# A change to a kernel

A Trainium2 kernel in Tile for eight cores. Each change is traced through the code before it is run; then its result is given, and at the end why.

## The inputs

From the reference program:

~~~python
kernel_name = 'mk_prb_d1_jaxref_r8_c0c512'
~~~

The reference program's inputs, by name, type and shape, before any split over the cores:

~~~text
L0_attn_hidden_states: bfloat16 [2, 512, 512]
L0_attn_qkv_w: bfloat16 [12288, 512]
L0_attn_out_w: bfloat16 [512, 4096]
L0_attn_gate_w: bfloat16 [4096, 512]
L0_attn_norm_w: bfloat16 [4096]
L0_ffn_W_base: bfloat16 [512, 512]
L0_ffn_b_base: bfloat16 [512]
L0_ffn_W_router: bfloat16 [8, 512]
L0_ffn_A: bfloat16 [8, 16, 512]
L0_ffn_B: bfloat16 [8, 512, 16]
~~~

## The kernel

This version passes the check below.

~~~python
import ml_dtypes
import numpy as np
from contextlib import ExitStack
import concourse.bass as bass
from concourse import mybir
F32 = mybir.dt.float32
BF16 = mybir.dt.bfloat16
AF = mybir.ActivationFunctionType
ALU = mybir.AluOpType
GROUPS = [list(range(8))]
ALL = ("core_a", "core_b", "hbm")
PIECES = [
    (0, (0, 1, 2, 3), 0, 512),
    (1, (0,), 0, 512),
    (1, (1,), 0, 512),
    (1, (2,), 0, 512),
    (1, (3,), 0, 256),
    (1, (3,), 256, 512),
]
ZP = [(0, (0, 1, 2, 3)), (1, (0, 1)), (1, (2, 3))]
def input_shard_spec():
    return {
        "L0_attn_qkv_w": (ALL, None),
        "L0_attn_gate_w": (ALL, None),
        "L0_attn_out_w": (None, ALL),
        "L0_attn_norm_w": (ALL,),
    }
def _slopes():
    h = np.arange(32, dtype=np.float64) + 1.0
    base = 1.0 / 2.0 ** (8.0 / 32)
    factor = 1.0 - 1 / (31 + 1e-05) + 1e-05
    return (base**h) * factor
def _decay_table():
    d = np.arange(256)[None, :] - np.arange(128)[:, None]
    e = np.exp(-_slopes()[None, :, None] * np.maximum(d, 0)[:, None, :]) * (d >= 0)[:, None, :]
    e = np.concatenate([e, e[:, :, 0:128]], axis=2)
    e = e.reshape(128, 8, 4, 384).transpose(1, 0, 2, 3)
    return np.ascontiguousarray(e).astype(ml_dtypes.bfloat16)
def _chunk_table():
    sl = _slopes().reshape(8, 1, 4, 1)
    qd = np.exp(-sl * (np.arange(256) + 1.0))
    qd = np.broadcast_to(qd, (8, 128, 4, 256)).reshape(8, 128, 1024)
    m = 128 * np.arange(2)[None, None, :, None] + np.arange(128)[None, :, None, None]
    kd = np.exp(-sl.reshape(8, 1, 1, 4) * (255.0 - m)).reshape(8, 128, 8)
    return np.concatenate([qd, kd], axis=2).astype(ml_dtypes.bfloat16)
def kernel(tc, ins, outs):
    nc = tc.nc
    x = ins["L0_attn_hidden_states"]
    qkv_w, gate_w = ins["L0_attn_qkv_w"], ins["L0_attn_gate_w"]
    out_w, norm_w = ins["L0_attn_out_w"], ins["L0_attn_norm_w"]
    W_base, b_base = ins["L0_ffn_W_base"], ins["L0_ffn_b_base"]
    W_router, A, B = ins["L0_ffn_W_router"], ins["L0_ffn_A"], ins["L0_ffn_B"]
    out = outs[0]
    decay_dram = nc.inline_tensor(_decay_table(), name="decay")
    chunk_dram = nc.inline_tensor(_chunk_table(), name="chunk")
    rp = np.arange(128) % 16
    sel_np = np.zeros((128, 2, 32), ml_dtypes.bfloat16)
    sel_np[np.arange(128), 0, rp] = 1.0
    sel_np[np.arange(128), 1, 16 + rp] = 1.0
    sel_dram = nc.inline_tensor(sel_np.reshape(128, 64), name="selmat")
    with ExitStack() as ctx:
        cst = ctx.enter_context(tc.tile_pool(name="cst", bufs=1))
        wk = ctx.enter_context(tc.tile_pool(name="wk", bufs=2))
        ps = ctx.enter_context(
            tc.tile_pool(name="ps", bufs=2, space=bass.MemoryType.PSUM)
        )
        ctx.enter_context(tc.manual_schedule())
        BUFS = {"proj": 3, "sc": 2, "at": 2, "misc": 1}
        def psum(shape, dt, tag, name):
            return ps.tile(shape, dt, name=name, tag=tag, bufs=BUFS[tag])
        xt = [cst.tile([128, 512], BF16, name=f"xt{i}") for i in range(4)]
        xt2 = [cst.tile([128, 2, 512], BF16, name=f"xu{i}") for i in range(2)]
        wqk = [cst.tile([128, 4, 256], BF16, name=f"wqk{h}") for h in range(4)]
        wvT = cst.tile([128, 4, 4, 128], BF16, name="wvT")
        gT = cst.tile([128, 4, 512], BF16, name="gT")
        owT = cst.tile([128, 4, 512], BF16, name="owT")
        wbT = cst.tile([128, 4, 512], BF16, name="wbT")
        AT = cst.tile([128, 4, 128], BF16, name="AT")
        T = cst.tile([128, 4, 384], BF16, name="T")
        QK = cst.tile([128, 1032], BF16, name="QK")
        nc.sync.dma_start(out=xt[0][:], in_=x[0, 0:128, :])
        tiny = cst.tile([128, 1], F32, name="tiny")
        warm = cst.tile([128, 512], BF16, name="warm")
        nc.vector.memset(tiny[:], 0.0)
        nc.vector.memset(warm[:], 1.0)
        for j in range(1, 4):
            nc.scalar.dma_start(out=xt[j][:], in_=x[0, 128 * j : 128 * j + 128, :])
        nc.scalar.activation(tiny[:], tiny[:], AF.Silu)
        for h in range(4):
            nc.sync.dma_start_transpose(wqk[h][:], qkv_w[384 * h : 384 * h + 256, :])
        for i in range(2):
            nc.sync.dma_start(
                out=xt2[i][:],
                in_=x[1, 256 * i : 256 * i + 256, :].rearrange("(t p) c -> p t c", p=128),
            )
        pid = nc.sync.partition_id()
        nc.sync.dma_start(
            out=T[:], in_=decay_dram[bass.ds(pid, 1)].rearrange("o p h c -> (o p) h c")
        )
        for h in range(4):
            r = 384 * h + 256
            nc.sync.dma_start_transpose(wvT[:, :, h, :], qkv_w[r : r + 128, :])
        nc.sync.dma_start(
            out=QK[:], in_=chunk_dram[bass.ds(pid, 1)].rearrange("o p c -> (o p) c")
        )
        nc.sync.dma_start_transpose(gT[:], gate_w[:, :])
        xo = cst.tile([128, 512], BF16, name="xo")
        sel = cst.tile([128, 2, 32], BF16, name="sel")
        self32 = cst.tile([128, 2, 32], F32, name="self32")
        nw = cst.tile([128, 4], BF16, name="nw")
        bb = cst.tile([128, 512], BF16, name="bb")
        wr = cst.tile([8, 512], BF16, name="wr")
        bn = cst.tile([128, 4, 8, 16], BF16, name="bn")
        BT = cst.tile([128, 4, 128], BF16, name="BT")
        with nc.allow_non_contiguous_dma(reason="small"):
            nc.sync.dma_start(out=nw[:], in_=norm_w[:].rearrange("(h p) -> p h", p=128))
        def own_loads():
            for b in range(2):
                nc.sync.dma_start(
                    out=xo[64 * b : 64 * b + 64, :],
                    in_=x[b].rearrange("(j s p) c -> s j p c", j=4, s=8)[
                        bass.ds(pid, 1)
                    ].rearrange("s j p c -> (s j) p c"),
                )
            with nc.allow_non_contiguous_dma(reason="small"):
                for ob in range(4):
                    nc.sync.dma_start(
                        out=bn[:, ob],
                        in_=B[:, 128 * ob : 128 * ob + 128, :].rearrange("e p r -> p e r"),
                    )
        def late_loads():
            nc.sync.dma_start(out=wr[:], in_=W_router[:, :])
            nc.sync.dma_start(
                out=sel[:], in_=sel_dram[:, :].rearrange("p (a m) -> p a m", a=2)
            )
            with nc.allow_non_contiguous_dma(reason="small"):
                nc.sync.dma_start(
                    out=bb[:],
                    in_=b_base[:].rearrange("(o c) -> o c", o=1).broadcast_to([128, 512]),
                )
            nc.sync.dma_start_transpose(AT[:], A[:, :, :].rearrange("e r d -> (e r) d"))
            nc.sync.dma_start_transpose(wbT[:], W_base[:, :])
            nc.sync.dma_start_transpose(BT[:], bn[:].rearrange("p o e r -> p (o e r)"))
        ident = cst.tile([128, 128], BF16, name="ident")
        nc.gpsimd.affine_select(
            out=ident[:], in_=warm[:, 0:128], pattern=[[-1, 128]],
            compare_op=ALU.is_equal, fill=0.0, base=0, channel_multiplier=1,
        )
        mhalf = cst.tile([128, 1], F32, name="mhalf")
        nc.vector.memset(mhalf[:], -0.5)
        pwm = psum([128, 512], F32, "misc", "pwarm")
        NW = 8
        for i in range(NW):
            nc.tensor.matmul(
                pwm[:], warm[:, 0:128], warm[:], start=(i == 0), stop=(i == NW - 1)
            )
        xnT = [cst.tile([128, 4, 512], BF16, name=f"xnT{b}") for b in range(2)]
        xoT = cst.tile([128, 4, 128], BF16, name="xoT")
        def ln_stats(t):
            st = wk.tile([128, 6], F32, name="st", bufs=9)
            mv = wk.tile([128, 2], F32, name="mv", bufs=9)
            rs = wk.tile([128, 1], F32, name="rs", bufs=9)
            ve = wk.tile([128, 1], F32, name="ve", bufs=9)
            nc.vector.bn_stats(st[:], t)
            nc.vector.bn_aggr(mv[:], st[:])
            nc.gpsimd.tensor_scalar(ve[:], mv[:, 1:2], 1e-5, None, op0=ALU.add)
            nc.gpsimd.tensor_tensor(rs[:], ve[:], mhalf[:], op=ALU.pow)
            return mv, rs
        def ln_norm(t, mr):
            mv, rs = mr
            xn = wk.tile([128, 512], BF16, name="xn", bufs=9)
            nc.vector.tensor_scalar(
                xn[:], t, mv[:, 0:1], rs[:], op0=ALU.subtract, op1=ALU.mult
            )
            return xn
        def transp(xn, dest):
            pt = psum([128, 4, 128], BF16, "at", "pt")
            for k in range(4):
                nc.tensor.transpose(pt[:, k], xn[:, 128 * k : 128 * k + 128], ident[:])
            nc.scalar.copy(dest, pt[:])
        q, k_, v, s_ = {}, {}, {}, {}
        tg = [cst.tile([128, 4, 512], F32, name=f"tg{b}") for b in range(2)]
        def proj_T(b, lhs, dest, func, scale):
            p = psum([128, 512], F32, "proj", "pp")
            for k in range(4):
                nc.tensor.matmul(
                    p[:], lhs(k), xnT[b][:, k], start=(k == 0), stop=(k == 3)
                )
            nc.scalar.activation(dest, p[:], func, scale=scale)
        def proj_v(b, j):
            p = psum([128, 512], F32, "proj", "pv")
            for k in range(4):
                nc.tensor.matmul(
                    p[:], xnT[b][:, k, 128 * j : 128 * j + 128],
                    wvT[:, k].rearrange("p h c -> p (h c)"),
                    start=(k == 0), stop=(k == 3),
                )
            r = cst.tile([128, 4, 128], BF16, name=f"v{b}{j}")
            nc.scalar.activation(r[:].rearrange("p h c -> p (h c)"), p[:], AF.Silu)
            v[b, j] = r
        def proj_1(b, h, d, o):
            r = cst.tile([128, 512], BF16, name=f"qk{o}_{b}{h}")
            proj_T(b, lambda k: wqk[h][:, k, o : o + 128], r[:], AF.Silu, 1.0)
            d[b, h] = r
        def proj_qk(b, h):
            proj_1(b, h, q, 0)
            proj_1(b, h, k_, 128)
        def proj_g(b, h):
            proj_T(
                b, lambda k: gT[:, k, 128 * h : 128 * h + 128], tg[b][:, h], AF.Tanh, 0.5
            )
        def score(b, h, *chunks):
            for c in chunks:
                p = psum([128, 384], F32, "sc", "psc")
                t = 256 * c
                nc.tensor.matmul(
                    p[:, 0:256], k_[b, h][:, t : t + 128], q[b, h][:, t : t + 256],
                    start=True, stop=True,
                )
                nc.tensor.matmul(
                    p[:, 256:384], k_[b, h][:, t + 128 : t + 256],
                    q[b, h][:, t + 128 : t + 256], start=True, stop=True,
                )
                s = wk.tile([128, 384], BF16, name=f"s{c}", tag=f"s{c}", bufs=8)
                nc.vector.tensor_tensor(s[:], p[:], T[:, h], op=ALU.mult)
                s_[b, c, h] = s
        kt, vd, qd, KV = {}, {}, {}, {}
        def k_tok(b, h):
            kt[b, h] = cst.tile([128, 2, 128], BF16, name=f"kt{b}{h}")
            nc.sync.dma_start_transpose(kt[b, h][:], k_[b, h][:, 0:256])
        def q_dec(b, h):
            qd[b, h] = cst.tile([128, 256], BF16, name=f"qd{b}{h}")
            nc.gpsimd.tensor_tensor(
                qd[b, h][:], q[b, h][:, 256:512], QK[:, 256 * h : 256 * h + 256], op=ALU.mult
            )
        def v_dec(b, j):
            vd[b, j] = cst.tile([128, 4, 128], BF16, name=f"vd{b}{j}")
            nc.gpsimd.tensor_tensor(
                vd[b, j][:], v[b, j][:],
                QK[:, 1024 + 4 * j : 1028 + 4 * j]
                .rearrange("p (h o) -> p h o", o=1)
                .broadcast_to([128, 4, 128]),
                op=ALU.mult,
            )
        def state(b):
            p = psum([128, 4, 128], F32, "at", "pkv")
            for h in range(4):
                for j in range(2):
                    nc.tensor.matmul(
                        p[:, h], kt[b, h][:, j], vd[b, j][:, h], start=(j == 0), stop=(j == 1)
                    )
            KV[b] = cst.tile([128, 4, 128], BF16, name=f"KV{b}")
            nc.scalar.copy(KV[b][:], p[:])
        y, sq, pa_ = {}, {}, {}
        def av(b, i, tag="at", hs=(0, 1, 2, 3)):
            n = len(hs)
            pa = psum([128, n, 128], F32, tag, "pa")
            for h in hs:
                c = i // 2
                ops = [(v[b, 2 * c][:, h], s_[b, c, h][:, 128 * (i % 2) : 128 * (i % 2) + 128])]
                if i % 2:
                    ops.append((v[b, i][:, h], s_[b, c, h][:, 256:384]))
                if c:
                    r = 128 * (i % 2)
                    ops.append((KV[b][:, h], qd[b, h][:, r : r + 128]))
                for m, (lt, rh) in enumerate(ops):
                    nc.tensor.matmul(
                        pa[:, h - hs[0]], lt, rh, start=(m == 0), stop=(m == len(ops) - 1)
                    )
            if hs[0] == 0:
                y[b, i] = wk.tile([128, 4, 128], BF16, name="y", bufs=4)
                sq[b, i] = wk.tile([128, 4, 128], BF16, name="sq", bufs=4)
            hr = slice(hs[0], hs[0] + n)
            nc.vector.scalar_tensor_tensor(
                y[b, i][:, hr], tg[b][:, hr, 128 * i : 128 * i + 128], 1.0, pa[:],
                op0=ALU.add, op1=ALU.mult,
            )
            pa_[b, i, hs[0]] = pa, hr
        pq_ = {}
        def square(b, i, h0=0):
            pa, hr = pa_[b, i, h0]
            nc.scalar.activation(sq[b, i][:, hr], pa[:], AF.Square)
        def ssq(b, i):
            if i == 0:
                pq_[b] = psum([128, 4], F32, "misc", "pq")
            for h in range(4):
                nc.tensor.matmul(
                    pq_[b][:, i : i + 1], sq[b, i][:, h], warm[:, 0:1],
                    start=(h == 0), stop=(h == 3),
                )
        ow2 = cst.tile([128, 4, 512], BF16, name="ow2")
        nwf = cst.tile([128, 4], F32, name="nwf")
        def prep_ow():
            nc.vector.tensor_scalar(nwf[:], nw[:], 32.0, None, op0=ALU.mult)
            for h in range(4):
                nc.vector.tensor_scalar(
                    ow2[:, h], owT[:, h], nwf[:, h : h + 1], None, op0=ALU.mult
                )
        NE = range(len(PIECES))
        SH = [[128, len(js), hi - lo] for _, js, lo, hi in PIECES]
        po = [cst.tile(SH[e], BF16, name=f"po{e}") for e in NE]
        rc = [cst.tile(SH[e], BF16, name=f"rc{e}") for e in NE]
        ev = [cst.tile(SH[e], BF16, name=f"ev{e}") for e in NE]
        zs = [cst.tile([128, len(js)], F32, name=f"zs{z}") for z, (_, js) in enumerate(ZP)]
        zr = [cst.tile([128, len(js)], F32, name=f"zr{z}") for z, (_, js) in enumerate(ZP)]
        def outproj(b, j, c0=0, c1=512, tag="proj", eng="act"):
            for e, (pb, js, lo, hi) in enumerate(PIECES):
                if pb == b and j in js and lo <= c0 and c1 <= hi:
                    break
            p = psum([128, c1 - c0], F32, tag, "po")
            for h in range(4):
                nc.tensor.matmul(
                    p[:], y[b, j][:, h], ow2[:, h, c0:c1], start=(h == 0), stop=(h == 3)
                )
            dst = po[e][:, js.index(j), c0 - lo : c1 - lo]
            if eng == "act":
                nc.scalar.copy(dst, p[:])
            else:
                nc.vector.tensor_copy(dst, p[:])
        base = cst.tile([128, 512], F32, name="base")
        F = {}
        def ffn_a():
            wrT = wk.tile([128, 4, 8], BF16, name="wrT")
            p = psum([128, 4, 8], BF16, "proj", "pwr")
            for k in range(4):
                nc.tensor.transpose(p[:, k], wr[:, 128 * k : 128 * k + 128], ident[:8, :8])
            nc.vector.tensor_copy(wrT[:], p[:])
            F["wrT"] = wrT
        def ffn_b():
            ph = psum([128, 136], F32, "proj", "phl")
            for k in range(4):
                nc.tensor.matmul(
                    ph[:, 128:136], xoT[:, k], F["wrT"][:, k], start=(k == 0), stop=(k == 3)
                )
            for k in range(4):
                nc.tensor.matmul(ph[:, 0:128], xoT[:, k], AT[:, k], start=(k == 0), stop=(k == 3))
            lg = wk.tile([128, 8], F32, name="lg")
            hh = wk.tile([128, 128], F32, name="hh")
            nc.vector.tensor_copy(lg[:], ph[:, 128:136])
            nc.vector.tensor_copy(hh[:], ph[:, 0:128])
            mx = wk.tile([128, 8], F32, name="mx")
            ix = wk.tile([128, 8], mybir.dt.uint32, name="ix")
            nc.vector.max(out=mx[:], in_=lg[:])
            nc.vector.max_index(out=ix[:], in_max=mx[:], in_values=lg[:])
            ixf = wk.tile([128, 2], F32, name="ixf")
            nc.vector.tensor_copy(ixf[:], ix[:, 0:2])
            df = wk.tile([128, 1], F32, name="df")
            nc.vector.tensor_tensor(df[:], mx[:, 0:1], mx[:, 1:2], op=ALU.subtract)
            th = wk.tile([128, 1], F32, name="th")
            nc.scalar.activation(th[:], df[:], AF.Tanh, scale=0.5)
            io8 = wk.tile([128, 8], F32, name="io8")
            nc.gpsimd.iota(
                io8[:], pattern=[[1, 8]], base=0, channel_multiplier=0,
                allow_small_or_imprecise_dtypes=True,
            )
            xb = wk.tile([128, 512], F32, name="xb")
            nc.gpsimd.tensor_tensor(xb[:], xo[:], bb[:], op=ALU.add)
            F.update(th=th, io8=io8, xb=xb, hh=hh, ixf=ixf)
        def ffn_c():
            w12 = wk.tile([128, 2], F32, name="w12")
            nc.vector.tensor_scalar(w12[:, 0:1], F["th"][:], 1.0, None, op0=ALU.add)
            nc.vector.tensor_scalar(
                w12[:, 1:2], F["th"][:], -1.0, 1.0, op0=ALU.mult, op1=ALU.add
            )
            cb = wk.tile([128, 2, 8], F32, name="cb")
            for i in range(2):
                nc.vector.tensor_scalar(
                    cb[:, i], F["io8"][:], F["ixf"][:, i : i + 1], w12[:, i : i + 1],
                    op0=ALU.is_equal, op1=ALU.mult,
                )
            cmb = wk.tile([128, 8], F32, name="cmb")
            nc.vector.tensor_tensor(cmb[:], cb[:, 0], cb[:, 1], op=ALU.add)
            hw = wk.tile([128, 8, 16], BF16, name="hw")
            nc.vector.tensor_tensor(
                hw[:], F["hh"][:].rearrange("p (e r) -> p e r", e=8),
                cmb[:].rearrange("p (e o) -> p e o", o=1).broadcast_to([128, 8, 16]),
                op=ALU.mult,
            )
            F["hw"] = hw
        def ffn_d():
            pw = psum([128, 128], BF16, "proj", "pw")
            nc.tensor.transpose(pw[:], F["hw"][:].rearrange("p e r -> p (e r)"), ident[:])
            hwT = wk.tile([128, 128], BF16, name="hwT")
            nc.vector.tensor_copy(hwT[:], pw[:])
            pf = psum([128, 512], F32, "proj", "pf")
            for k in range(4):
                nc.tensor.matmul(pf[:], xoT[:, k], wbT[:, k], start=(k == 0), stop=False)
            nc.tensor.matmul(pf[:], hwT[:], BT[:].rearrange("p o c -> p (o c)"), start=False, stop=True)
            nc.vector.tensor_tensor(base[:], pf[:], F["xb"][:], op=ALU.add)
        rr = [cst.tile([128, 1], F32, name=f"rr{b}") for b in range(2)]
        def z_send(z):
            b, js = ZP[z]
            nc.vector.tensor_copy(zs[z][:], pq_[b][:, js[0] : js[-1] + 1])
            s = SEMS.pop(0)
            inc = cc.remote_dma_broadcast_einops(
                zr[z][:], zs[z][:], remote_sem=s,
                rearrange="R (S p) j -> S (R p) j", sizes={"p": 16},
            )
            cc.wait_inc(s, inc, acquire=[zr[z][:]])
        def z_finish(z, tag="sc"):
            b, js = ZP[z]
            pz = psum([128, 1], F32, tag, "pz")
            for g in range(js[0] // 2, js[-1] // 2 + 1):
                o = slice(64 * b + 32 * g, 64 * b + 32 * g + 32)
                for a in range(2):
                    i = 2 * g + a - js[0]
                    nc.tensor.matmul(
                        pz[o, :], self32[:, a], zr[z][:, i : i + 1],
                        start=(a == 0), stop=(a == 1),
                    )
            o = slice(64 * b + 16 * js[0], 64 * b + 16 * js[-1] + 16)
            ms = wk.tile([128, 1], F32, name="ms")
            nc.vector.tensor_scalar(ms[o, :], pz[o, :], 4096 * 1e-5, None, op0=ALU.add)
            nc.gpsimd.tensor_tensor(rr[b][o, :], ms[o, :], mhalf[o, :], op=ALU.pow)
        def a2a(e):
            s = SEMS.pop(0)
            inc = cc.remote_dma_broadcast_einops(
                rc[e][:], po[e][:], remote_sem=s,
                rearrange="R (S p) j c -> S (R p) j c", sizes={"p": 16},
            )
            cc.wait_inc(s, inc, acquire=[rc[e][:]])
        res = [cst.tile([128, SH[e][2]], BF16, name=f"res{e}") for e in NE]
        def reduce(e, tag="sc"):
            b, js, c0, c1 = PIECES[e]
            lo, hi = 64 * b + 32 * (js[0] // 2), 64 * b + 32 * (js[-1] // 2) + 32
            pr = psum([128, c1 - c0], F32, tag, "pr")
            for g in range(2):
                o = slice(64 * b + 32 * g, 64 * b + 32 * g + 32)
                use = [j for j in js if j // 2 == g]
                for n, j in enumerate(use):
                    nc.tensor.matmul(
                        pr[o, :], sel[:, j % 2], rc[e][:, js.index(j)],
                        start=(n == 0), stop=(n == len(use) - 1),
                    )
            o = slice(lo, hi)
            nc.vector.scalar_tensor_tensor(
                res[e][o, :], pr[o, :], rr[b][o, 0:1], base[o, c0:c1],
                op0=ALU.mult, op1=ALU.add,
            )
        def gather(e):
            b, js, c0, c1 = PIECES[e]
            r0 = 64 * b + 16 * js[0]
            s = SEMS.pop(0)
            inc = cc.remote_dma_broadcast_einops(
                ev[e][:], res[e][r0 : r0 + 16 * len(js), :], remote_sem=s,
                repeat="R (j p) c -> S (R p) j c", sizes={"p": 16},
            )
            cc.wait_inc(s, inc, acquire=[ev[e][:]])
            nc.sync.dma_start(
                out=out[b, 128 * js[0] : 128 * js[-1] + 128, c0:c1].rearrange(
                    "(j q) c -> q j c", q=128
                ),
                in_=ev[e][:],
            )
        pqk = {}
        pqk[0, 0] = psum([128, 512], F32, "proj", "pp")
        pqk[0, 128] = psum([128, 512], F32, "proj", "pp")
        pqk[1, 0] = psum([128, 512], F32, "proj", "pp")
        pqk[1, 128] = psum([128, 512], F32, "sc", "pp2")
        def qk_tile(j):
            c = slice(128 * j, 128 * j + 128)
            for (h, o), p in pqk.items():
                for k in range(4):
                    nc.tensor.matmul(
                        p[:, c], wqk[h][:, k, o : o + 128], xnT[0][:, k, c],
                        start=(k == 0), stop=(k == 3),
                    )
        mr = {}
        mr[0] = ln_stats(xt[0][:])
        mr[1] = ln_stats(xt[1][:])
        transp(ln_norm(xt[0][:], mr[0]), xnT[0][:, :, 0:128])
        mr[2] = ln_stats(xt[2][:])
        transp(ln_norm(xt[1][:], mr[1]), xnT[0][:, :, 128:256])
        qk_tile(0)
        mr[3] = ln_stats(xt[3][:])
        transp(ln_norm(xt[2][:], mr[2]), xnT[0][:, :, 256:384])
        qk_tile(1)
        transp(ln_norm(xt[3][:], mr[3]), xnT[0][:, :, 384:512])
        qk_tile(2)
        qk_tile(3)
        for (h, o), p in pqk.items():
            r = cst.tile([128, 512], BF16, name=f"qk{o}_0{h}")
            nc.scalar.activation(r[:], p[:], AF.Silu)
            (q if o == 0 else k_)[0, h] = r
        XB = [xt2[0][:, 0], xt2[0][:, 1], xt2[1][:, 0], xt2[1][:, 1]]
        m = [ln_stats(t) for t in XB]
        for i in range(4):
            nc.sync.dma_start_transpose(
                xnT[1][:, :, 128 * i : 128 * i + 128], ln_norm(XB[i], m[i])[:]
            )
        nc.sync.dma_start_transpose(owT[:], out_w[:, :])
        for h in range(2):
            k_tok(0, h)
            q_dec(0, h)
        proj_1(0, 2, q, 0)
        q_dec(0, 2)
        proj_1(0, 2, k_, 128)
        k_tok(0, 2)
        score(0, 0, 0, 1)
        proj_1(0, 3, q, 0)
        q_dec(0, 3)
        proj_1(0, 3, k_, 128)
        k_tok(0, 3)
        own_loads()
        late_loads()
        score(0, 1, 0, 1)
        proj_v(0, 0)
        v_dec(0, 0)
        score(0, 2, 0)
        proj_v(0, 1)
        v_dec(0, 1)
        score(0, 2, 1)
        proj_v(0, 2)
        score(0, 3, 0, 1)
        proj_v(0, 3)
        for h in range(4):
            proj_g(0, h)
        mo = ln_stats(xo[:])
        prep_ow()
        proj_1(1, 0, k_, 128)
        state(0)
        k_tok(1, 0)
        av(0, 0)
        av(0, 1)
        nc.sync.dma_start_transpose(xoT[:], ln_norm(xo[:], mo)[:])
        proj_1(1, 1, k_, 128)
        k_tok(1, 1)
        square(0, 0)
        square(0, 1)
        outproj(0, 0)
        proj_1(1, 2, k_, 128)
        k_tok(1, 2)
        ssq(0, 0)
        av(0, 2)
        outproj(0, 1)
        square(0, 2)
        av(0, 3)
        ssq(0, 1)
        proj_1(1, 3, k_, 128)
        k_tok(1, 3)
        square(0, 3)
        ssq(0, 2)
        outproj(0, 2)
        proj_1(1, 0, q, 0)
        q_dec(1, 0)
        ssq(0, 3)
        outproj(0, 3)
        proj_1(1, 1, q, 0)
        q_dec(1, 1)
        score(1, 0, 0, 1)
        seen = cst.tile([1, 8], BF16, name="seen")
        for i, t in enumerate((wbT, BT, xoT, AT, owT, xnT[1], kt[0, 3], kt[1, 3])):
            nc.gpsimd.tensor_copy(seen[:, i : i + 1], t[0:1, 0, 0:1])
        nc.vector.tensor_copy(self32[:], sel[:])
        with tc.collective(
            replica_groups=GROUPS,
            shared_outs=[t[:] for t in rc + ev + zr],
            sems=len(ZP) + 2 * len(PIECES),
        ) as cc:
            SEMS = list(cc.sems)
            z_send(0)
            a2a(0)
            proj_1(1, 2, q, 0)
            q_dec(1, 2)
            score(1, 1, 0, 1)
            ffn_a()
            proj_1(1, 3, q, 0)
            q_dec(1, 3)
            ffn_b()
            score(1, 2, 0, 1)
            proj_v(1, 0)
            v_dec(1, 0)
            score(1, 3, 0, 1)
            z_finish(0, "misc")
            ffn_c()
            proj_v(1, 1)
            v_dec(1, 1)
            proj_g(1, 0)
            ffn_d()
            proj_g(1, 1)
            state(1)
            reduce(0)
            gather(0)
            proj_g(1, 2)
            proj_g(1, 3)
            av(1, 0)
            av(1, 1)
            square(1, 0)
            square(1, 1)
            proj_v(1, 2)
            outproj(1, 0)
            ssq(1, 0)
            ssq(1, 1)
            z_send(1)
            a2a(1)
            proj_v(1, 3)
            z_finish(1)
            outproj(1, 1)
            a2a(2)
            reduce(1)
            gather(1)
            av(1, 2)
            square(1, 2)
            av(1, 3, "sc", (0, 1))
            square(1, 3, 0)
            av(1, 3, "sc", (2, 3))
            square(1, 3, 2)
            reduce(2, "at")
            gather(2)
            outproj(1, 2, 0, 256)
            outproj(1, 2, 256, 512)
            ssq(1, 2)
            ssq(1, 3)
            z_send(2)
            a2a(3)
            outproj(1, 3, 0, 256)
            a2a(4)
            outproj(1, 3, 256, 512)
            a2a(5)
            z_finish(2, "at")
            for e in (3, 4, 5):
                reduce(e)
                gather(e)
~~~

## The check

Each version is built for the chip and then run in the instruction-level simulator with its race detector on. The run must end, and the outputs must be finite and agree with the reference within bounds. A version can fail by a data race, a semaphore race, a deadlock, NaN or inf, wrong values, a read of memory that it has not written, or a refusal by the build. The simulator fills memory that was never written with NaN and refuses most reads of bytes that still belong to an earlier tile. Tile gives a tile its slot at its first write; tiles of one tag take their slots in the order in which the code first writes them, while other ready work may be reordered; a deadlock over slots is found when the kernel is built.

## Change 1, to the kernel above

~~~diff
--- before.py
+++ after.py
@@ -70,8 +70,7 @@
             return ps.tile(shape, dt, name=name, tag=tag, bufs=BUFS[tag])
         xt = [cst.tile([128, 512], BF16, name=f"xt{i}") for i in range(4)]
         xt2 = [cst.tile([128, 2, 512], BF16, name=f"xu{i}") for i in range(2)]
-        wqk = [cst.tile([128, 4, 256], BF16, name=f"wqk{h}") for h in range(4)]
-        wvT = cst.tile([128, 4, 4, 128], BF16, name="wvT")
+        W = cst.tile([128, 4, 4, 384], BF16, name="W")
         gT = cst.tile([128, 4, 512], BF16, name="gT")
         owT = cst.tile([128, 4, 512], BF16, name="owT")
         wbT = cst.tile([128, 4, 512], BF16, name="wbT")
@@ -87,7 +86,8 @@
             nc.scalar.dma_start(out=xt[j][:], in_=x[0, 128 * j : 128 * j + 128, :])
         nc.scalar.activation(tiny[:], tiny[:], AF.Silu)
         for h in range(4):
-            nc.sync.dma_start_transpose(wqk[h][:], qkv_w[384 * h : 384 * h + 256, :])
+            n = 256 if h < 2 else 384
+            nc.sync.dma_start_transpose(W[:, :, h, 0:n], qkv_w[384 * h : 384 * h + n, :])
         for i in range(2):
             nc.sync.dma_start(
                 out=xt2[i][:],
@@ -97,9 +97,9 @@
         nc.sync.dma_start(
             out=T[:], in_=decay_dram[bass.ds(pid, 1)].rearrange("o p h c -> (o p) h c")
         )
-        for h in range(4):
+        for h in range(2):
             r = 384 * h + 256
-            nc.sync.dma_start_transpose(wvT[:, :, h, :], qkv_w[r : r + 128, :])
+            nc.sync.dma_start_transpose(W[:, :, h, 256:384], qkv_w[r : r + 128, :])
         nc.sync.dma_start(
             out=QK[:], in_=chunk_dram[bass.ds(pid, 1)].rearrange("o p c -> (o p) c")
         )
@@ -122,9 +122,10 @@
                         bass.ds(pid, 1)
                     ].rearrange("s j p c -> (s j) p c"),
                 )
+        def bn_loads():
             with nc.allow_non_contiguous_dma(reason="small"):
                 for ob in range(4):
-                    nc.sync.dma_start(
+                    nc.gpsimd.dma_start(
                         out=bn[:, ob],
                         in_=B[:, 128 * ob : 128 * ob + 128, :].rearrange("e p r -> p e r"),
                     )
@@ -178,7 +179,7 @@
             for k in range(4):
                 nc.tensor.transpose(pt[:, k], xn[:, 128 * k : 128 * k + 128], ident[:])
             nc.scalar.copy(dest, pt[:])
-        q, k_, v, s_ = {}, {}, {}, {}
+        q, v, s_ = {}, {}, {}
         tg = [cst.tile([128, 4, 512], F32, name=f"tg{b}") for b in range(2)]
         def proj_T(b, lhs, dest, func, scale):
             p = psum([128, 512], F32, "proj", "pp")
@@ -188,23 +189,42 @@
                 )
             nc.scalar.activation(dest, p[:], func, scale=scale)
         def proj_v(b, j):
-            p = psum([128, 512], F32, "proj", "pv")
+            p = psum([128, 4, 128], F32, "proj", "pv")
             for k in range(4):
                 nc.tensor.matmul(
                     p[:], xnT[b][:, k, 128 * j : 128 * j + 128],
-                    wvT[:, k].rearrange("p h c -> p (h c)"),
+                    W[:, k, :, 256:384],
                     start=(k == 0), stop=(k == 3),
                 )
             r = cst.tile([128, 4, 128], BF16, name=f"v{b}{j}")
-            nc.scalar.activation(r[:].rearrange("p h c -> p (h c)"), p[:], AF.Silu)
+            nc.scalar.activation(r[:], p[:], AF.Silu)
             v[b, j] = r
-        def proj_1(b, h, d, o):
-            r = cst.tile([128, 512], BF16, name=f"qk{o}_{b}{h}")
-            proj_T(b, lambda k: wqk[h][:, k, o : o + 128], r[:], AF.Silu, 1.0)
-            d[b, h] = r
-        def proj_qk(b, h):
-            proj_1(b, h, q, 0)
-            proj_1(b, h, k_, 128)
+        KT = {
+            (b, i): cst.tile([128, 2, 2, 256], BF16, name=f"K{b}{i}")
+            for b in range(2) for i in range(2)
+        }
+        def kk(b, h, t):
+            return KT[b, h // 2][:, t // 256, h % 2, t % 256 : t % 256 + 128]
+        def silu_qk(b, h, o, p):
+            if o == 0:
+                q[b, h] = cst.tile([128, 512], BF16, name=f"q{b}{h}")
+                nc.scalar.activation(q[b, h][:], p[:], AF.Silu)
+            else:
+                nc.scalar.activation(
+                    KT[b, h // 2][:, :, h % 2], p[:].rearrange("p (a c) -> p a c", a=2), AF.Silu
+                )
+        def proj_qk(b, h, o):
+            p = psum([128, 512], F32, "proj", "pp")
+            for k in range(4):
+                nc.tensor.matmul(
+                    p[:], W[:, k, h, o : o + 128], xnT[b][:, k], start=(k == 0), stop=(k == 3)
+                )
+            silu_qk(b, h, o, p)
+        def proj_q(b, h):
+            proj_qk(b, h, 0)
+            q_dec(b, h)
+        def proj_k(b, h):
+            proj_qk(b, h, 128)
         def proj_g(b, h):
             proj_T(
                 b, lambda k: gT[:, k, 128 * h : 128 * h + 128], tg[b][:, h], AF.Tanh, 0.5
@@ -214,20 +234,22 @@
                 p = psum([128, 384], F32, "sc", "psc")
                 t = 256 * c
                 nc.tensor.matmul(
-                    p[:, 0:256], k_[b, h][:, t : t + 128], q[b, h][:, t : t + 256],
+                    p[:, 0:256], kk(b, h, t), q[b, h][:, t : t + 256],
                     start=True, stop=True,
                 )
                 nc.tensor.matmul(
-                    p[:, 256:384], k_[b, h][:, t + 128 : t + 256],
+                    p[:, 256:384], kk(b, h, t + 128),
                     q[b, h][:, t + 128 : t + 256], start=True, stop=True,
                 )
                 s = wk.tile([128, 384], BF16, name=f"s{c}", tag=f"s{c}", bufs=8)
                 nc.vector.tensor_tensor(s[:], p[:], T[:, h], op=ALU.mult)
                 s_[b, c, h] = s
         kt, vd, qd, KV = {}, {}, {}, {}
-        def k_tok(b, h):
-            kt[b, h] = cst.tile([128, 2, 128], BF16, name=f"kt{b}{h}")
-            nc.sync.dma_start_transpose(kt[b, h][:], k_[b, h][:, 0:256])
+        def k_tok(b, i):
+            kt[b, i] = cst.tile([128, 4, 128], BF16, name=f"kt{b}{i}")
+            nc.sync.dma_start_transpose(
+                kt[b, i][:], KT[b, i][:, 0].rearrange("p h c -> p (h c)")
+            )
         def q_dec(b, h):
             qd[b, h] = cst.tile([128, 256], BF16, name=f"qd{b}{h}")
             nc.gpsimd.tensor_tensor(
@@ -243,11 +265,11 @@
                 op=ALU.mult,
             )
         def state(b):
-            p = psum([128, 4, 128], F32, "at", "pkv")
+            p = psum([128, 4, 128], F32, "proj", "pkv")
             for h in range(4):
                 for j in range(2):
                     nc.tensor.matmul(
-                        p[:, h], kt[b, h][:, j], vd[b, j][:, h], start=(j == 0), stop=(j == 1)
+                        p[:, h], kt[b, h // 2][:, 2 * (h % 2) + j], vd[b, j][:, h], start=(j == 0), stop=(j == 1)
                     )
             KV[b] = cst.tile([128, 4, 128], BF16, name=f"KV{b}")
             nc.scalar.copy(KV[b][:], p[:])
@@ -462,7 +484,7 @@
             for (h, o), p in pqk.items():
                 for k in range(4):
                     nc.tensor.matmul(
-                        p[:, c], wqk[h][:, k, o : o + 128], xnT[0][:, k, c],
+                        p[:, c], W[:, k, h, o : o + 128], xnT[0][:, k, c],
                         start=(k == 0), stop=(k == 3),
                     )
         mr = {}
@@ -479,9 +501,7 @@
         qk_tile(2)
         qk_tile(3)
         for (h, o), p in pqk.items():
-            r = cst.tile([128, 512], BF16, name=f"qk{o}_0{h}")
-            nc.scalar.activation(r[:], p[:], AF.Silu)
-            (q if o == 0 else k_)[0, h] = r
+            silu_qk(0, h, o, p)
         XB = [xt2[0][:, 0], xt2[0][:, 1], xt2[1][:, 0], xt2[1][:, 1]]
         m = [ln_stats(t) for t in XB]
         for i in range(4):
@@ -489,21 +509,20 @@
                 xnT[1][:, :, 128 * i : 128 * i + 128], ln_norm(XB[i], m[i])[:]
             )
         nc.sync.dma_start_transpose(owT[:], out_w[:, :])
-        for h in range(2):
-            k_tok(0, h)
-            q_dec(0, h)
-        proj_1(0, 2, q, 0)
-        q_dec(0, 2)
-        proj_1(0, 2, k_, 128)
-        k_tok(0, 2)
+        bn_loads()
+        q_dec(0, 0)
+        q_dec(0, 1)
+        proj_q(0, 2)
+        proj_k(0, 2)
         score(0, 0, 0, 1)
-        proj_1(0, 3, q, 0)
-        q_dec(0, 3)
-        proj_1(0, 3, k_, 128)
-        k_tok(0, 3)
+        proj_q(0, 3)
+        score(0, 1, 0)
+        proj_k(0, 3)
+        k_tok(0, 0)
+        k_tok(0, 1)
         own_loads()
         late_loads()
-        score(0, 1, 0, 1)
+        score(0, 1, 1)
         proj_v(0, 0)
         v_dec(0, 0)
         score(0, 2, 0)
@@ -511,45 +530,42 @@
         v_dec(0, 1)
         score(0, 2, 1)
         proj_v(0, 2)
-        score(0, 3, 0, 1)
+        score(0, 3, 0)
         proj_v(0, 3)
+        score(0, 3, 1)
         for h in range(4):
             proj_g(0, h)
+        prep_ow()
         mo = ln_stats(xo[:])
-        prep_ow()
-        proj_1(1, 0, k_, 128)
-        state(0)
-        k_tok(1, 0)
+        proj_k(1, 0)
         av(0, 0)
         av(0, 1)
+        state(0)
         nc.sync.dma_start_transpose(xoT[:], ln_norm(xo[:], mo)[:])
-        proj_1(1, 1, k_, 128)
-        k_tok(1, 1)
+        proj_k(1, 1)
+        k_tok(1, 0)
         square(0, 0)
         square(0, 1)
         outproj(0, 0)
-        proj_1(1, 2, k_, 128)
-        k_tok(1, 2)
+        proj_k(1, 2)
         ssq(0, 0)
         av(0, 2)
         outproj(0, 1)
         square(0, 2)
         av(0, 3)
         ssq(0, 1)
-        proj_1(1, 3, k_, 128)
-        k_tok(1, 3)
+        proj_k(1, 3)
+        k_tok(1, 1)
         square(0, 3)
         ssq(0, 2)
         outproj(0, 2)
-        proj_1(1, 0, q, 0)
-        q_dec(1, 0)
+        proj_q(1, 0)
         ssq(0, 3)
         outproj(0, 3)
-        proj_1(1, 1, q, 0)
-        q_dec(1, 1)
-        score(1, 0, 0, 1)
+        proj_q(1, 1)
+        score(1, 0, 0)
         seen = cst.tile([1, 8], BF16, name="seen")
-        for i, t in enumerate((wbT, BT, xoT, AT, owT, xnT[1], kt[0, 3], kt[1, 3])):
+        for i, t in enumerate((wbT, BT, xoT, AT, owT, xnT[1], kt[0, 1], kt[1, 1])):
             nc.gpsimd.tensor_copy(seen[:, i : i + 1], t[0:1, 0, 0:1])
         nc.vector.tensor_copy(self32[:], sel[:])
         with tc.collective(
@@ -560,22 +576,24 @@
             SEMS = list(cc.sems)
             z_send(0)
             a2a(0)
-            proj_1(1, 2, q, 0)
-            q_dec(1, 2)
-            score(1, 1, 0, 1)
+            proj_q(1, 2)
+            score(1, 0, 1)
+            score(1, 1, 0)
             ffn_a()
-            proj_1(1, 3, q, 0)
-            q_dec(1, 3)
+            proj_q(1, 3)
+            score(1, 1, 1)
             ffn_b()
-            score(1, 2, 0, 1)
+            score(1, 2, 0)
             proj_v(1, 0)
             v_dec(1, 0)
-            score(1, 3, 0, 1)
+            score(1, 2, 1)
             z_finish(0, "misc")
             ffn_c()
             proj_v(1, 1)
             v_dec(1, 1)
+            score(1, 3, 0)
             proj_g(1, 0)
+            score(1, 3, 1)
             ffn_d()
             proj_g(1, 1)
             state(1)
~~~

### Trace

1. The hunks, in order.
- Tiles: `wqk[0..3]` and `wvT` become one `W` [128,4,4,384], indexed (contraction block k, head, column).
- Loads: heads 0 and 1 fetch 256 rows first; heads 2 and 3 fetch 384. A second loop fetches columns 256:384 for heads 0 and 1.
- `bn_loads` leaves `own_loads`; its four DMAs go to the gpsimd queue.
- `k_` disappears. `proj_v` uses a 4-D-sliced moving operand. New: `KT`, `kk`, `silu_qk`, `proj_q`, `proj_k`; `proj_qk` is redefined.
- `score` reads `kk`; `k_tok` handles a head pair; `state` moves from tag "at" to "proj" and reads `kt[b, h // 2]`.
- `qk_tile` and the loop over `pqk` use `W` and `silu_qk`.
- The schedule is reordered: scores split, `prep_ow` before `ln_stats(xo)`, `state(0)` after two `av`s, `seen` reads `kt[0,1]` and `kt[1,1]`.

2. Is every byte of `W` written before it is read? First loop: h=0,1 write `W[:, :, h, 0:256]` from rows 384h to 384h+256; h=2 writes 0:384 from rows 768..1151; h=3 from 1152..1535. Second loop: h=0 writes 256:384 from row 256, h=1 from row 640. All 4×384 columns are covered once. Each destination is [128,4,n] from n rows of 512 columns, n being 256, 384 or 128, all multiples of 16. Inner runs start at h·768 or h·768+512 bytes within a k block of 3072 bytes, so the 32-byte alignment that the Trainium skill's DMA page asks of a transpose destination holds. All are issued on sync, so there is a single transposing stream.

3. Do the matmuls take legal operands? The stationary `W[:, k, h, o : o + 128]` is [128,128] with unit step. The moving `W[:, k, :, 256:384]` is [128,4,128] with head step 384, 512 columns. The output `p` [128,4,128] F32 is 2048 bytes, one bank. Result order is head, then column, which matches the old `p h c` flattening, and `nc.scalar.activation(r[:], p[:], AF.Silu)` has equal shapes. Closed.

4. Does the K layout agree between writer and readers? `silu_qk` writes `KT[b, h // 2][:, :, h % 2]`, [128,2,256], from `p` split with a = token // 256. `kk` reads `[:, t // 256, h % 2, t % 256 : t % 256 + 128]`.
For c=0: t=0 gives a=0, 0:128; t+128=128 gives a=0, 128:256. For c=1: t=256 gives a=1, 0:128; 384 gives a=1, 128:256. Each slice is the token range that the old code read.

5. Does `k_tok` put blocks where `state` looks? `KT[b, i][:, 0]` is [128,2,256], contiguous, flattened to [128,512]. The transpose fills `kt` [128,4,128], block n from columns 128n. Head parity g and token half j lie at column 256g+128j, block 2g+j. `state` reads `kt[b, h // 2][:, 2 * (h % 2) + j]`: h=0,j=0 is block 0 of pair 0; h=1,j=1 is block 3 of pair 0; h=3,j=0 is block 2 of pair 1. These agree.

6. Are both heads of a pair written by the time of each `k_tok`? `k_tok(0,0)`: heads 0 and 1 come from the `pqk` loop, whose keys are (0,0),(0,128),(1,0),(1,128). `k_tok(0,1)` follows `proj_k(0,2)` and `proj_k(0,3)`. `k_tok(1,0)` follows `proj_k(1,1)`; `k_tok(1,1)` follows `proj_k(1,3)`. No `KT` element is rewritten, so no later write chases a transpose.

7. Who supplies q and the decayed q? `proj_q` calls `q_dec` after `silu_qk`. Heads 0,1 of batch 0 get `q_dec(0,0)` and `q_dec(0,1)` explicitly; 2 and 3 go through `proj_q`. Batch 1 has all four: two before the collective, two inside. Every score comes after both its q and k: `score(0,3,0)` after `proj_k(0,3)`, `score(1,2,0)` after `proj_q(1,2)`. All sixteen (b,c,h) are still produced: (0,1,0)/(0,1,1) and (0,2) and (0,3) split; (1,0,0) before the collective, (1,0,1) inside; (1,3,0) and (1,3,1) before `av(1,0)`. Tags s0 and s1 hold 8 tiles each in 8 slots.

8. Can `state` on "proj" deadlock over three slots? Near it the proj order is the last `proj_g(0,h)`, `proj_k(1,0)`, `pkv`, `proj_k(1,1)`, `po`. Each is released by an ACT read coded straight after its matmuls. `av(0,0)` and `av(0,1)` fill both "at" slots; `state(0)` no longer asks for one, so the squares coming after it are not needed first. `av(0,2)` takes the slot freed by `square(0,0)` and the DVE product, both coded earlier. KV is first read at i=2, so moving `state(0)` behind i=0,1 is harmless. Inside the collective `state(1)` precedes `av(1,0)`, and proj entries before it drain on ACT or DVE.
Bank count stays 3+2+2+1=8.

9. Can the sc order jam? `score(0,0,0)`, `(0,0,1)`, `(0,1,0)` precede `proj_k(0,3)` on the PE; the third waits for a DVE product that needs T, loaded on sync well ahead of `k_tok(0,0)`. DVE work in front of it is the batch 1 norms, whose gpsimd inputs do not depend on sync's later work. Later, `score(1,3,0)` sits behind `z_finish(0,"misc")` on both PE and DVE in the same relative order; it needs only remote data from `z_send(0)`, already coded. No cycle.

10. Is the move of `bn` to gpsimd safe? `bn_loads()` is called before `late_loads()`, whose BT transpose on sync reads `bn`; Tile tracks that edge. The former sync DMA could not cast, so the dtypes match, and a plain strided copy is allowed from GpSimd. Each DMA has 128×8 runs of 32 bytes, about 64 descriptors per engine per side: 1 KiB-scale rings, four times, against a 16 KiB carveout per partition. Being no transpose, it adds no second transpose stream.

11. Do transposes still end before remote writes? The hang page warns about that pairing. `seen` reads BT, xoT, `kt[0,1]` and `kt[1,1]`, but not `kt[1,0]`. However, Tile is stated to serialize transposes against remote-DMA sends, which closes it. Slice `t[0:1, 0, 0:1]` fits a [128,4,128] tile.

12. Space: `W` is 12288 bytes against 8192+4096; KT 8192 against eight 1024-byte k tiles; kt 4×1024 against 8×512. There is no growth. The moved `prep_ow` waits for owT, issued earlier on sync than anything that waits on it.

13. Weighing: no fault was found on any hunk. The riskiest new access is the paired `k_tok` and its block index, closed by `kt[b, h // 2][:, 2 * (h % 2) + j]`. Residual doubt rests on builder acceptance of the strided 384-row transpose and on the gpsimd DMA. The forecast is a pass.

Verdict before the run: it passes the check (chance of passing: 84 in 100).

### Result

The version passed the check.

## Why change 1 passed

A near version deadlocked:

~~~text
concourse.bass_interp.DeadlockException: Deadlock detected!
Tile pkv_574 (needed by I-575, InstMatmult from kernel.py::271) is waiting for a slot of tag 'at' of pool 'ps' (bufs=2); all of that tag's slots are held by pa_554, pa_562.
If the tiles on a line above must be live at the same time, raise bufs= for their tag or give some of them another tag.
Core 0, ins I-576, InstMatmult from kernel.py::271 deadlocked waiting for instruction I-575, InstMatmult from kernel.py::271 to start in instruction I-576
Core 0, ins I-577, InstMatmult from kernel.py::271 deadlocked waiting for instruction I-576, InstMatmult from kernel.py::271 to start in instruction I-577
[cut]
~~~

From that version to this one:

~~~diff
--- before.py
+++ after.py
@@ -266,5 +266,5 @@
             )
         def state(b):
-            p = psum([128, 4, 128], F32, "at", "pkv")
+            p = psum([128, 4, 128], F32, "proj", "pkv")
             for h in range(4):
                 for j in range(2):
~~~

The easiest place to break was `state(0)`, which the change moves behind `av(0, 0)` and `av(0, 1)`. Tag "at" has two slots (`"at": 2`), and each `pa` stays live until its last reader, `square(0, 0)` or `square(0, 1)`, both coded after `state(0)`.

The near version kept "at" for `pkv`. Its message says so directly: `pkv_574` waits for a slot of tag 'at', held by `pa_554` and `pa_562`. The rest of the cycle is cut; likely it closes on the ScalarE. There `nc.scalar.copy(KV[b][:], p[:])` stands ahead of the squares and needs `pkv`, while `pkv` needs a square to free its slot. Tile found this during the build, so that version gave no program.

In this version `psum([128, 4, 128], F32, "proj", "pkv")` draws on three slots. The "proj" tiles before it, from `proj_g` and `proj_k(1, 0)`, are read by activations coded before the KV copy, so a slot comes free without any square. Late KV costs nothing: `av` uses it only under `if c`, from i=2.

The kernel before the change kept "at" safely because its `state(0)` preceded both `av` calls. The rule that a tile takes its slot at first write, in code order within a tag, comes from the check's description.

The trace in hindsight. Step 8 decided it: it saw `av(0,0)` and `av(0,1)` fill both "at" slots, and that with "proj" the squares coded later "are not needed first". That is the near version's fault, named before its message was seen. The ScalarE copy ahead of the squares was not spelled out as the closing link. Step 13 ranked the paired `k_tok` as the riskiest access; the near run shows the tag of `pkv` was the place that breaks.

The pass settles the two doubts of step 13 for the build and simulator: the 384-row transposes into `W` and the `bn` loads on gpsimd were accepted. Neither was run on a chip. Step 11 rests on the stated serializing of transposes against remote sends.

To carry over. When a change moves a PSUM producer behind others of its tag, count the tag's slots at its first write, and check whether the reads that free them are coded after it, behind its own evacuation on the same engine.
